# Packing the constant selection matrices into one input and deriving the cross-batch penalty on chip

A Trainium2 kernel in raw Bass, reviewed for correctness before it was run.

## The reference

~~~python
import numpy as np
import jax
import jax.numpy as jnp
def _softmax(x, axis=-1):
    return jax.nn.softmax(x, axis=axis)
def _gelu(x):
    return jax.nn.gelu(x, approximate=True)
def _silu(x):
    return jax.nn.silu(x)
def _sigmoid(x):
    return jax.nn.sigmoid(x)
def _layernorm(x, axis=-1, eps=1e-05):
    m = jnp.mean(x, axis=axis, keepdims=True)
    v = jnp.var(x, axis=axis, keepdims=True)
    return (x - m) / jnp.sqrt(v + eps)
def _scatter_add(tgt, idx, src, axis=0):
    return tgt.at[idx].add(src)
def _segment_sum(src, seg, n):
    return jax.ops.segment_sum(src, seg, n)
kernel_name = 'mk_rec_standalone_d1_rec_r8_511369'
def setup_inputs(seed: int=0):
    np.random.seed(seed)
    _w = jnp.asarray
    def _rec_inputs():
        import jax
        import jax.numpy as jnp
        _rk = jax.random.key(seed)
        r_candidate_news_vector = -0.000392918 + 0.999932 * jax.random.normal(jax.random.fold_in(_rk, 1), (512, 64, 256), jnp.float32)
        r_clicked_news_vector = 2.81802e-05 + 1.00001 * jax.random.normal(jax.random.fold_in(_rk, 2), (512, 64, 256), jnp.float32)
        r_mask_cand = jax.random.bernoulli(jax.random.fold_in(_rk, 3), 0.5074, (512, 64))
        r_mask_hist = jax.random.bernoulli(jax.random.fold_in(_rk, 4), 0.5117, (512, 64))
        return (r_candidate_news_vector, r_clicked_news_vector, r_mask_cand, r_mask_hist)
    r_candidate_news_vector, r_clicked_news_vector, r_mask_cand, r_mask_hist = _rec_inputs()
    def _L0_rec_setup():
        import jax, jax.numpy as jnp
        import numpy as np
        B, C, H, D, HID = (1024, 64, 64, 256, 256)
        key = jax.random.key(seed)
        k1, k2, k3, k4, k5, k6, k7, k8 = jax.random.split(key, 8)
        candidate_news_vector = jax.random.normal(k1, (B, C, D), dtype=jnp.float32)
        clicked_news_vector = jax.random.normal(k2, (B, H, D), dtype=jnp.float32)
        mask_cand = jax.random.randint(k3, (B, C), 0, 2).astype(bool).at[:, 0].set(True)
        mask_hist = jax.random.randint(k4, (B, H), 0, 2).astype(bool).at[:, 0].set(True)
        s1 = 1.0 / np.sqrt(2 * D)
        s2 = 1.0 / np.sqrt(HID)
        W1 = jax.random.uniform(k5, (HID, 2 * D), minval=-s1, maxval=s1, dtype=jnp.float32)
        b1 = jax.random.uniform(k6, (HID,), minval=-s1, maxval=s1, dtype=jnp.float32)
        W2 = jax.random.uniform(k7, (1, HID), minval=-s2, maxval=s2, dtype=jnp.float32)
        b2 = jax.random.uniform(k8, (1,), minval=-s2, maxval=s2, dtype=jnp.float32)
        return {'candidate_news_vector': candidate_news_vector, 'clicked_news_vector': clicked_news_vector, 'mask_cand': mask_cand, 'mask_hist': mask_hist, 'W1': W1, 'b1': b1, 'W2': W2, 'b2': b2}
    _L0_rec_all = _L0_rec_setup()
    _L0_rec_in = {k: v for k, v in _L0_rec_all.items() if k in ('W1', 'b1', 'W2', 'b2')}
    del _L0_rec_all
    return {'r_candidate_news_vector': r_candidate_news_vector, 'r_clicked_news_vector': r_clicked_news_vector, 'r_mask_cand': r_mask_cand, 'r_mask_hist': r_mask_hist, 'L0_rec_W1': _L0_rec_in['W1'], 'L0_rec_b1': _L0_rec_in['b1'], 'L0_rec_W2': _L0_rec_in['W2'], 'L0_rec_b2': _L0_rec_in['b2']}
def reference(r_candidate_news_vector, r_clicked_news_vector, r_mask_cand, r_mask_hist, L0_rec_W1, L0_rec_b1, L0_rec_W2, L0_rec_b2):
    import jax
    import jax.numpy as jnp
    def _L0_rec_ref(candidate_news_vector, clicked_news_vector, mask_cand, mask_hist, W1, b1, W2, b2):
        import jax, jax.numpy as jnp
        import numpy as np
        B, C, H, D, HID = (1024, 64, 64, 256, 256)
        d = candidate_news_vector.shape[-1]
        w2 = W2[0]
        v_c = W1[:, :d].T @ w2
        v_h = W1[:, d:].T @ w2
        bias = jnp.dot(w2, b1) + b2[0]
        scores = jnp.einsum('bcd,d->bc', candidate_news_vector, v_c)[:, :, None] + jnp.einsum('bhd,d->bh', clicked_news_vector, v_h)[:, None, :] + bias
        neg = jnp.finfo(scores.dtype).min
        scores = jnp.where(mask_hist[:, None, :], scores, neg)
        weights = jax.nn.softmax(scores, axis=-1)
        weights = jnp.where(mask_cand[:, :, None], weights, 0.0)
        user_vector = jnp.einsum('bch,bhd->bcd', weights, clicked_news_vector)
        return user_vector
    y = _L0_rec_ref(r_candidate_news_vector, r_clicked_news_vector, r_mask_cand, r_mask_hist, L0_rec_W1, L0_rec_b1, L0_rec_W2, L0_rec_b2)
    return y
_drawn_inputs = setup_inputs
def setup_inputs(seed=0):
    import zlib
    import numpy as np
    out = dict(_drawn_inputs(seed))
    spreads = {}
    factors = {}
    for name, (base, spread) in spreads.items():
        noise = np.random.default_rng([zlib.crc32(name.encode()), seed]).standard_normal(out[name].shape)
        drawn = base * np.exp(spread * noise) if base else spread * noise
        out[name] = jnp.asarray(drawn.astype(out[name].dtype))
    for name, factor in factors.items():
        out[name] = (out[name] * factor).astype(out[name].dtype)
    return out
~~~

## The kernel before

This version passed the check below.

~~~python
from contextlib import ExitStack
import concourse.bass as bass
from concourse import mybir
ALU = mybir.AluOpType
ACT = mybir.ActivationFunctionType
F32 = mybir.dt.float32
U8 = mybir.dt.uint8
BF16 = mybir.dt.bfloat16
AX_X = mybir.AxisListType.X
P = 128
PAIRS = 8
UNROLL = 8
CAND_RING = 4
GROUP = 4
SLACK = 64.0
CAP = 2.0 ** 126
def candidate_attention_kernel(
    nc: bass.Bass,
    cand: bass.AP,
    clicked: bass.AP,
    mask_cand: bass.AP,
    mask_hist: bass.AP,
    w1: bass.AP,
    b1: bass.AP,
    w2: bass.AP,
    b2: bass.AP,
    identity: bass.AP,
    same_parity: bass.AP,
    quarter: bass.AP,
    place_candidate: bass.AP,
    other_batch: bass.AP,
    out: bass.AP,
):
    B, C, D = cand.shape
    H = clicked.shape[1]
    HID = w1.shape[0]
    KT = HID // P
    NPAIR = B // 2
    CHUNKS = NPAIR // PAIRS
    ROUNDS = CHUNKS // UNROLL
    EIGHTH = 2 * C * PAIRS // P
    CONSTS = 5
    MT = NPAIR // P
    GROUPS = PAIRS // GROUP
    QUARTERS = PAIRS // 2
    ROW = D + D // 4
    ONES = 2
    assert 2 * H == P and 2 * C == P and 2 * D == 512 and PAIRS * C == 512
    clicked_v = clicked.rearrange("(k i b) h d -> k (b h) i d", i=PAIRS, b=2)
    out_v = out.rearrange("(k i b) c d -> k (b c) i d", i=PAIRS, b=2)
    cand_v = cand.rearrange("(k n) (q j) d -> k (n q) (j d)", n=2 * PAIRS, j=EIGHTH)
    with ExitStack() as ctx:
        def sb(name, shape, dt=F32):
            return ctx.enter_context(nc.sbuf_tensor(name, shape, dt))
        def ps(name):
            return ctx.enter_context(nc.psum_tensor(name, [P, 512], F32))
        def sem(name):
            return ctx.enter_context(nc.semaphore(name))
        clicked_sb = [sb(f"clicked{u}", [P, PAIRS, ROW]) for u in range(UNROLL)]
        cand_sb = [sb(f"cand{u}", [P, EIGHTH, D]) for u in range(CAND_RING)]
        out_sb = [sb(f"out{u}", [P, PAIRS, D]) for u in range(UNROLL)]
        ident = sb("ident", [P, P])
        parity = sb("parity", [P, P])
        quarter_of = sb("quarter_of", [P, QUARTERS, 1])
        gather = sb("gather", [P, QUARTERS, P])
        neg_place_c = sb("neg_place_c", [P, 2, 8])
        other = sb("other", [P, P])
        ones_row = sb("ones_row", [1, P])
        ones_col = sb("ones_col", [P, 1])
        warm = sb("warm", [1, 1])
        w1_sb = sb("w1_sb", [P, KT, 2 * D])
        w2_sb = sb("w2_sb", [P, KT])
        w2_wide = sb("w2_wide", [P, KT, P])
        b1_sb = sb("b1_sb", [P, KT])
        b2_sb = sb("b2_sb", [1, 1])
        v_sb = sb("v_sb", [P, 2 * D])
        bias_sb = sb("bias_sb", [P, 1])
        hist_u8 = sb("hist_u8", [P, MT, P], U8)
        keep_u8 = sb("keep_u8", [P, MT, P], U8)
        hist_f = sb("hist_f", [P, MT, P])
        keep_f = sb("keep_f", [P, MT, P])
        cap = sb("cap", [P, NPAIR])
        keep = sb("keep", [P, NPAIR])
        product = sb("product", [P, PAIRS, D], BF16)
        s_h = [sb(f"s_h{u}", [P, PAIRS]) for u in range(2)]
        s_hm = [sb(f"s_hm{u}", [P, PAIRS, P // PAIRS]) for u in range(2)]
        s_c = [sb(f"s_c{u}", [P, EIGHTH]) for u in range(2)]
        top = [sb(f"top{u}", [P, 1]) for u in range(2)]
        ceiling = [sb(f"ceiling{u}", [P, 1]) for u in range(2)]
        raw_shift = [sb(f"raw_shift{u}", [P, EIGHTH]) for u in range(2)]
        shift = [sb(f"shift{u}", [P, EIGHTH]) for u in range(2)]
        shift_placed = [sb(f"shift_placed{u}", [P, 2, 8, EIGHTH]) for u in range(2)]
        weights = [sb(f"weights{u}", [P, PAIRS, P]) for u in range(2)]
        inv_sum = [sb(f"inv_sum{n}", [P, GROUP]) for n in range(GROUPS)]
        scale = [sb(f"scale{n}", [P, GROUP]) for n in range(GROUPS)]
        user_ps = ctx.enter_context(nc.psum_tensor("user_ps", [P, GROUP, 512], F32))
        exponent_ps = ps("exponent_ps")
        turned_ps = ps("turned_ps")
        bias_ps = ps("bias_ps")
        clicked_in = [sem(f"clicked_in{u}") for u in range(UNROLL)]
        cand_in = [sem(f"cand_in{u}") for u in range(CAND_RING)]
        stored = [sem(f"stored{u}") for u in range(UNROLL)]
        weights_in = sem("weights_in")
        consts_in = sem("consts_in")
        masks_in = sem("masks_in")
        zeroed = sem("zeroed")
        rows_ready = sem("rows_ready")
        ones_ready = sem("ones_ready")
        gather_ready = sem("gather_ready")
        w2_ready = sem("w2_ready")
        v_ready = sem("v_ready")
        v_copied = sem("v_copied")
        masks_cast = sem("masks_cast")
        masks_turned = sem("masks_turned")
        masks_ready = sem("masks_ready")
        h_dots = sem("h_dots")
        c_dots = sem("c_dots")
        h_masked = sem("h_masked")
        h_turned = sem("h_turned")
        top_found = sem("top_found")
        ceiling_found = sem("ceiling_found")
        shifted = sem("shifted")
        shift_held = sem("shift_held")
        placed = sem("placed")
        exponents = sem("exponents")
        exp_done = sem("exp_done")
        inverted = sem("inverted")
        scale_ready = sem("scale_ready")
        users_ready = sem("users_ready")
        users_taken = sem("users_taken")
        block = ctx.enter_context(nc.Block())
        @block.sync
        def _(sp):
            sp.dma_start(w1_sb[:], w1.rearrange("(p t) n -> p t n", t=KT)).then_inc(weights_in, 16)
            sp.dma_start(w2_sb[:], w2.rearrange("a (p t) -> (a p) t", t=KT)).then_inc(weights_in, 16)
            sp.dma_start(b1_sb[:], b1.rearrange("(p t) -> p t", t=KT)).then_inc(weights_in, 16)
            sp.dma_start(b2_sb[:], b2.rearrange("(a n) -> a n", a=1)).then_inc(weights_in, 16)
            def load_clicked(k, u, again):
                if again:
                    sp.wait_ge(users_ready, GROUPS * (k - UNROLL + 1))
                sp.dma_start(clicked_sb[u][:, :, 0:D], clicked_v[k]).then_inc(clicked_in[u], 16)
            def load_cand(k, u, again):
                if again:
                    sp.wait_ge(c_dots, k - CAND_RING + 1)
                sp.dma_start(cand_sb[u % CAND_RING][:], cand_v[k]).then_inc(cand_in[u % CAND_RING], 16)
            def store(k, u):
                sp.wait_ge(users_taken, PAIRS * (k + 1))
                sp.dma_start(out_v[k], out_sb[u][:]).then_inc(stored[u], 16)
            load_clicked(0, 0, False)
            for flat, mask in ((hist_u8, mask_hist), (keep_u8, mask_cand)):
                sp.dma_start(flat[:], mask.rearrange("(t p b) h -> p t (b h)", p=P, b=2)).then_inc(masks_in, 16)
            sp.dma_start(ident[:], identity).then_inc(consts_in, 16)
            sp.dma_start(parity[:], same_parity).then_inc(consts_in, 16)
            sp.dma_start(quarter_of[:], quarter).then_inc(consts_in, 16)
            sp.dma_start(neg_place_c[:], place_candidate).then_inc(consts_in, 16)
            sp.dma_start(other[:], other_batch).then_inc(consts_in, 16)
            load_cand(0, 0, False)
            for u in range(1, UNROLL):
                load_clicked(u, u, False)
                load_cand(u, u, u >= CAND_RING)
            with sp.Fori(0, ROUNDS - 1) as g:
                for u in range(UNROLL):
                    k = g * UNROLL + u
                    load_clicked(k + UNROLL, u, True)
                    load_cand(k + UNROLL, u, True)
                    store(k, u)
            for u in range(UNROLL):
                store(CHUNKS - UNROLL + u, u)
            for u in range(UNROLL):
                sp.wait_ge(stored[u], 16 * ROUNDS)
        @block.gpsimd
        def _(pool):
            for u in range(2):
                nc.gpsimd.memset(weights[u][:], 0.0).then_inc(zeroed, 1)
            for u in range(UNROLL):
                nc.gpsimd.memset(clicked_sb[u][:, :, D:D + ONES], 1.0).then_inc(ones_ready, 1)
            pool.wait_ge(masks_in, 32)
            nc.gpsimd.tensor_copy(hist_f[:], hist_u8[:]).then_inc(masks_cast, 1)
            nc.gpsimd.tensor_copy(keep_f[:], keep_u8[:]).then_inc(masks_cast, 1)
            pool.wait_ge(consts_in, 16 * CONSTS)
            nc.gpsimd.tensor_tensor(gather[:], parity[:].unsqueeze(1).to_broadcast([P, QUARTERS, P]),
                                    quarter_of[:].to_broadcast([P, QUARTERS, P]), ALU.mult).then_inc(gather_ready, 1)
        @block.vector
        def _(dve):
            nc.vector.memset(ones_row[:], 1.0)
            nc.vector.memset(ones_col[:], 1.0).then_inc(rows_ready, 1)
            dve.wait_ge(weights_in, 64)
            nc.vector.tensor_copy(w2_wide[:], w2_sb[:].unsqueeze(2).to_broadcast([P, KT, P])).then_inc(w2_ready, 1)
            dve.wait_ge(v_ready, 1)
            nc.vector.tensor_copy(v_sb[:, D:2 * D], exponent_ps[:, 0:D]).then_inc(v_copied, 1)
            dve.wait_ge(v_copied, 1)
            def slot_filled(k, u, ring):
                return (k - u % ring) * (16 // ring) + 16
            def clicked_dots(k, u, lo, hi):
                if lo == 0:
                    dve.wait_ge(clicked_in[u], slot_filled(k, u, UNROLL))
                for j in range(lo, hi):
                    last = nc.vector.tensor_tensor_reduce(
                        out=product[:, j, :], in0=clicked_sb[u][:, j, 0:D], in1=v_sb[:, D:2 * D], scale=1.0, scalar=0.0,
                        op0=ALU.mult, op1=ALU.add, accum_out=s_h[u % 2][:, j:j + 1])
                if hi == PAIRS:
                    last.then_inc(h_dots, 1)
            def cand_dots(k, u, lo, hi):
                if lo == 0:
                    dve.wait_ge(cand_in[u % CAND_RING], slot_filled(k, u, CAND_RING))
                rows = cand_sb[u % CAND_RING]
                for j in range(lo, hi):
                    last = nc.vector.tensor_tensor_reduce(
                        out=rows[:, j, :], in0=rows[:, j, :], in1=v_sb[:, 0:D], scale=1.0, scalar=0.0,
                        op0=ALU.mult, op1=ALU.add, accum_out=s_c[u % 2][:, j:j + 1])
                if hi == EIGHTH:
                    last.then_inc(c_dots, 1)
            def mask_scores(k, u):
                dve.wait_ge(h_dots, k + 1)
                wide = [P, PAIRS, P // PAIRS]
                nc.vector.scalar_tensor_tensor(
                    out=s_hm[u % 2][:], in0=s_h[u % 2][:].unsqueeze(2).to_broadcast(wide), scalar=bias_sb[:, 0:1],
                    in1=cap[:, bass.ds(k * PAIRS, PAIRS)].unsqueeze(2).to_broadcast(wide), op0=ALU.add,
                    op1=ALU.min).then_inc(h_masked, 1)
            def batch_top(k, u):
                dve.wait_ge(h_turned, k + 1)
                nc.vector.tensor_reduce(top[u % 2][:], turned_ps[:, 0:P], AX_X, ALU.max).then_inc(top_found, 1)
            def shift_ceiling(k, u):
                dve.wait_ge(top_found, k + 1)
                nc.vector.tensor_scalar(ceiling[u % 2][:], top[u % 2][:], SLACK, None,
                                        ALU.add).then_inc(ceiling_found, 1)
            def row_shift(k, u):
                dve.wait_ge(top_found, k + 1)
                dve.wait_ge(c_dots, k + 1)
                nc.vector.scalar_tensor_tensor(out=raw_shift[u % 2][:], in0=s_c[u % 2][:], scalar=top[u % 2][:, 0:1],
                                               in1=s_c[u % 2][:], op0=ALU.add, op1=ALU.subtract).then_inc(shifted, 1)
            def hold_shift(k, u):
                dve.wait_ge(ceiling_found, k + 1)
                dve.wait_ge(shifted, k + 1)
                nc.vector.tensor_scalar(shift[u % 2][:], raw_shift[u % 2][:], top[u % 2][:, 0:1],
                                        ceiling[u % 2][:, 0:1], ALU.max, ALU.min).then_inc(shift_held, 1)
            def place_shift(k, u):
                dve.wait_ge(shift_held, k + 1)
                nc.vector.tensor_tensor(
                    shift_placed[u % 2][:],
                    neg_place_c[:].unsqueeze(3).to_broadcast([P, 2, 8, EIGHTH]),
                    shift[u % 2][:].unsqueeze(1).unsqueeze(1).to_broadcast([P, 2, 8, EIGHTH]),
                    ALU.mult).then_inc(placed, 1)
            def invert_sums(k, n):
                dve.wait_ge(users_ready, GROUPS * k + n + 1)
                nc.vector.reciprocal(inv_sum[n][:], user_ps[:, :, D]).then_inc(inverted, 1)
            def row_scale(k, n):
                dve.wait_ge(inverted, GROUPS * k + n + 1)
                nc.vector.tensor_tensor(scale[n][:], inv_sum[n][:], keep[:, bass.ds(k * PAIRS + n * GROUP, GROUP)],
                                        ALU.mult).then_inc(scale_ready, 1)
            def set_up_rest():
                dve.wait_ge(v_ready, 2)
                nc.vector.tensor_copy(v_sb[:, 0:D], turned_ps[:, 0:D]).then_inc(v_copied, 1)
                nc.vector.tensor_copy(bias_sb[:], bias_ps[:, 0:1]).then_inc(v_copied, 1)
                dve.wait_ge(masks_turned, 2 * MT)
                nc.vector.tensor_scalar(cap[:], user_ps[:, 0, 0:NPAIR], 0.5, 2.0 * CAP, ALU.subtract,
                                        ALU.mult).then_inc(masks_ready, 1)
                nc.vector.tensor_copy(keep[:], user_ps[:, 1, 0:NPAIR]).then_inc(masks_ready, 1)
                dve.wait_ge(consts_in, 16 * CONSTS)
                dve.wait_ge(v_copied, 3)
                dve.wait_ge(masks_ready, 2)
            def step(k, u, behind, behind2):
                clicked_dots(k, u, 0, 2)
                if behind:
                    row_shift(k - 1, u - 1)
                clicked_dots(k, u, 2, 3)
                if behind:
                    hold_shift(k - 1, u - 1)
                clicked_dots(k, u, 3, 4)
                if behind:
                    place_shift(k - 1, u - 1)
                clicked_dots(k, u, 4, 5)
                if behind2:
                    invert_sums(k - 2, 0)
                clicked_dots(k, u, 5, 6)
                if behind2:
                    row_scale(k - 2, 0)
                clicked_dots(k, u, 6, PAIRS)
                if not behind:
                    set_up_rest()
                cand_dots(k, u, 0, 1)
                mask_scores(k, u)
                cand_dots(k, u, 1, 5)
                batch_top(k, u)
                cand_dots(k, u, 5, 6)
                shift_ceiling(k, u)
                cand_dots(k, u, 6, 7)
                if behind2:
                    invert_sums(k - 2, 1)
                cand_dots(k, u, 7, EIGHTH)
                if behind2:
                    row_scale(k - 2, 1)
            for u in range(UNROLL):
                step(u, u, u >= 1, u >= 2)
            with dve.Fori(1, ROUNDS) as g:
                for u in range(UNROLL):
                    step(g * UNROLL + u, u, True, True)
            row_shift(CHUNKS - 1, 1)
            hold_shift(CHUNKS - 1, 1)
            place_shift(CHUNKS - 1, 1)
            for k in (CHUNKS - 2, CHUNKS - 1):
                for n in range(GROUPS):
                    invert_sums(k, n)
                    row_scale(k, n)
        @block.tensor
        def _(pe):
            pe.wait_ge(w2_ready, 1)
            for t in range(KT):
                last = nc.tensor.matmul(exponent_ps[:, 0:D], w2_wide[:, t, :], w1_sb[:, t, D:2 * D],
                                        start=(t == 0), stop=(t == KT - 1))
            last.then_inc(v_ready, 1)
            for t in range(KT):
                nc.tensor.matmul(turned_ps[:, 0:D], w2_wide[:, t, :], w1_sb[:, t, 0:D],
                                 start=(t == 0), stop=(t == KT - 1))
            for t in range(KT):
                nc.tensor.matmul(bias_ps[:, 0:1], w2_wide[:, t, :], b1_sb[:, t:t + 1], start=(t == 0), stop=False)
            pe.wait_ge(rows_ready, 1)
            nc.tensor.matmul(bias_ps[:, 0:1], ones_row[:], b2_sb[:], start=False, stop=True).then_inc(v_ready, 1)
            pe.wait_ge(consts_in, 16 * CONSTS)
            pe.wait_ge(masks_cast, 2)
            for n, flat in enumerate((hist_f, keep_f)):
                for t in range(MT):
                    nc.tensor.transpose(user_ps[:, n, t * P:(t + 1) * P], flat[:, t, :], ident[:]).then_inc(masks_turned, 1)
            pe.wait_ge(v_copied, 3)
            pe.wait_ge(masks_ready, 2)
            pe.wait_ge(gather_ready, 1)
            def turn_scores(k, u):
                pe.wait_ge(h_masked, k + 1)
                nc.tensor.matmul(turned_ps[:, 0:P], s_hm[u % 2][:].rearrange("p i n -> p (i n)"), ident[:],
                                 start=True, stop=False)
                nc.tensor.matmul(turned_ps[:, 0:P], ident[:], other[:], start=False, stop=True).then_inc(h_turned, 1)
            def spread_exponents(k, u, again):
                if again:
                    pe.wait_ge(exp_done, k)
                nc.tensor.matmul(exponent_ps[:], ident[:], s_hm[u % 2][:, :, 0:1].to_broadcast([P, PAIRS, C]),
                                 start=True, stop=False)
                pe.wait_ge(placed, k + 1)
                for r in range(QUARTERS):
                    last = nc.tensor.matmul(exponent_ps[:, r * 2 * C:(r + 1) * 2 * C], gather[:, r, :],
                                            shift_placed[u % 2][:].rearrange("p i q j -> p (i q j)"),
                                            start=False, stop=(r == QUARTERS - 1))
                last.then_inc(exponents, 1)
            def products(k, u, n, banks_used=True):
                pe.wait_ge(exp_done, k + 1)
                for b in range(GROUP):
                    i = n * GROUP + b
                    if banks_used:
                        pe.wait_ge(users_taken, PAIRS * k + i - GROUP + 1)
                    last = nc.tensor.matmul(user_ps[:, b, 0:D + ONES], weights[u % 2][:, i, :],
                                            clicked_sb[u][:, i, 0:D + ONES], start=True, stop=True)
                last.then_inc(users_ready, 1)
            def step(k, u, behind1, behind2, behind3):
                if behind2:
                    products(k - 2, (u - 2) % UNROLL, 0, behind3)
                if behind1:
                    spread_exponents(k - 1, u - 1, behind2)
                turn_scores(k, u)
                if behind2:
                    products(k - 2, (u - 2) % UNROLL, 1)
            pe.wait_ge(ones_ready, UNROLL)
            for u in range(UNROLL):
                step(u, u, u >= 1, u >= 2, u >= 3)
            with pe.Fori(1, ROUNDS) as g:
                for u in range(UNROLL):
                    step(g * UNROLL + u, u, True, True, True)
            products(CHUNKS - 2, UNROLL - 2, 0)
            spread_exponents(CHUNKS - 1, UNROLL - 1, True)
            products(CHUNKS - 2, UNROLL - 2, 1)
            products(CHUNKS - 1, UNROLL - 1, 0)
            products(CHUNKS - 1, UNROLL - 1, 1)
        @block.scalar
        def _(act):
            def exponentials(k, u):
                act.wait_ge(exponents, k + 1)
                e = exponent_ps[:].rearrange("p (i c) -> p i c", c=C)
                nc.scalar.activation(weights[u % 2][0:H, :, 0:C], e[0:H], ACT.Exp)
                nc.scalar.activation(weights[u % 2][H:P, :, C:2 * C], e[H:P], ACT.Exp).then_inc(exp_done, 1)
            def take_users(k, u, n, again):
                act.wait_ge(scale_ready, GROUPS * k + n + 1)
                if again is not None and n == 0:
                    act.wait_ge(stored[u], again)
                for b in range(GROUP):
                    nc.scalar.activation(out_sb[u][:, n * GROUP + b, :], user_ps[:, b, 0:D], ACT.Copy,
                                         scale=scale[n][:, b:b + 1]).then_inc(users_taken, 1)
            act.wait_ge(rows_ready, 1)
            nc.scalar.activation(warm[:], ones_col[0:1, :], ACT.Exp)
            act.wait_ge(zeroed, 2)
            exponentials(0, 0)
            def step(k, u, again, last=False):
                take_users(k, u, 0, again)
                if not last:
                    exponentials(k + 1, u + 1)
                take_users(k, u, 1, again)
            for u in range(UNROLL):
                step(u, u, None)
            with act.Fori(1, ROUNDS - 1) as g:
                for u in range(UNROLL):
                    step(g * UNROLL + u, u, 16 * g)
            for u in range(UNROLL):
                step((ROUNDS - 1) * UNROLL + u, u, 16 * (ROUNDS - 1), u == UNROLL - 1)
_INS = ["r_candidate_news_vector", "r_clicked_news_vector", "r_mask_cand", "r_mask_hist",
        "L0_rec_W1", "L0_rec_b1", "L0_rec_W2", "L0_rec_b2"]
def _placements():
    import numpy as np
    p = np.arange(P)
    ident = np.eye(P, dtype=np.float32)
    parity = (((p[:, None] // 8) % 2) == (p[None, :] // 64)).astype(np.float32)
    quarter = (p[:, None, None] // 32 == np.arange(4)[None, :, None]).astype(np.float32)
    place_c = -((p[:, None, None] // 16 % 2 == np.arange(2)[None, :, None])
                & (p[:, None, None] % 8 == np.arange(8)[None, None, :])).astype(np.float32)
    other = -CAP * (((p[:, None] // 8) % 2) != (p[None, :] // 64)).astype(np.float32)
    return {"identity": ident, "same_parity": parity, "quarter": quarter, "place_candidate": place_c, "other_batch": other}
def kernel(**inputs):
    import numpy as np
    import concourse.bacc as bacc
    from concourse import mybir as _mybir
    from concourse.bass_utils import run_bass_kernel_spmd
    nc = bacc.Bacc("TRN2", target_bir_lowering=False, num_devices=1)
    arrays, args = {}, []
    for name, a in [(n, inputs[n]) for n in _INS] + list(_placements().items()):
        a = np.ascontiguousarray(a)
        arrays[f"in_{name}_dram"] = a
        args.append(nc.dram_tensor(f"in_{name}_dram", a.shape, _mybir.dt.from_np(a.dtype), kind="ExternalInput").ap())
    shape = inputs["r_candidate_news_vector"].shape
    args.append(nc.dram_tensor("out_0_dram", shape, F32, kind="ExternalOutput").ap())
    candidate_attention_kernel(nc, *args)
    r = run_bass_kernel_spmd(nc, [arrays], core_ids=[0])
    return r.results[0]["out_0_dram"]
~~~

## The change

The five constant inputs (identity, parity, quarter, candidate placement, other-batch penalty) become one `[128, 276]` tensor named `selections`, loaded by a single DMA into `selection_sb`. Its columns are sliced into the views `ident`, `parity`, `quarter_of` and `neg_place_c`. The penalty matrix `other` is no longer loaded; GpSimd computes it from `parity` as `(parity - 1) * CAP` right after building `gather`. The aim is fewer start-up DMAs and less HBM traffic, with the steady-state pipeline unchanged.

~~~diff
--- before.py
+++ after.py
@@ -23,13 +23,9 @@
     w1: bass.AP,
     b1: bass.AP,
     w2: bass.AP,
     b2: bass.AP,
-    identity: bass.AP,
-    same_parity: bass.AP,
-    quarter: bass.AP,
-    place_candidate: bass.AP,
-    other_batch: bass.AP,
+    selections: bass.AP,
     out: bass.AP,
 ):
     B, C, D = cand.shape
     H = clicked.shape[1]
@@ -38,9 +34,8 @@
     NPAIR = B // 2
     CHUNKS = NPAIR // PAIRS
     ROUNDS = CHUNKS // UNROLL
     EIGHTH = 2 * C * PAIRS // P
-    CONSTS = 5
     MT = NPAIR // P
     GROUPS = PAIRS // GROUP
     QUARTERS = PAIRS // 2
     ROW = D + D // 4
@@ -58,13 +53,14 @@
             return ctx.enter_context(nc.semaphore(name))
         clicked_sb = [sb(f"clicked{u}", [P, PAIRS, ROW]) for u in range(UNROLL)]
         cand_sb = [sb(f"cand{u}", [P, EIGHTH, D]) for u in range(CAND_RING)]
         out_sb = [sb(f"out{u}", [P, PAIRS, D]) for u in range(UNROLL)]
-        ident = sb("ident", [P, P])
-        parity = sb("parity", [P, P])
-        quarter_of = sb("quarter_of", [P, QUARTERS, 1])
+        selection_sb = sb("selection_sb", [P, 2 * P + QUARTERS + 16])
+        ident = selection_sb[:, 0:P]
+        parity = selection_sb[:, P:2 * P]
+        quarter_of = selection_sb[:, 2 * P:2 * P + QUARTERS]
+        neg_place_c = selection_sb[:, 2 * P + QUARTERS:].rearrange("p (i q) -> p i q", i=2)
         gather = sb("gather", [P, QUARTERS, P])
-        neg_place_c = sb("neg_place_c", [P, 2, 8])
         other = sb("other", [P, P])
         ones_row = sb("ones_row", [1, P])
         ones_col = sb("ones_col", [P, 1])
         warm = sb("warm", [1, 1])
@@ -148,13 +144,9 @@
                 sp.dma_start(out_v[k], out_sb[u][:]).then_inc(stored[u], 16)
             load_clicked(0, 0, False)
             for flat, mask in ((hist_u8, mask_hist), (keep_u8, mask_cand)):
                 sp.dma_start(flat[:], mask.rearrange("(t p b) h -> p t (b h)", p=P, b=2)).then_inc(masks_in, 16)
-            sp.dma_start(ident[:], identity).then_inc(consts_in, 16)
-            sp.dma_start(parity[:], same_parity).then_inc(consts_in, 16)
-            sp.dma_start(quarter_of[:], quarter).then_inc(consts_in, 16)
-            sp.dma_start(neg_place_c[:], place_candidate).then_inc(consts_in, 16)
-            sp.dma_start(other[:], other_batch).then_inc(consts_in, 16)
+            sp.dma_start(selection_sb[:], selections).then_inc(consts_in, 16)
             load_cand(0, 0, False)
             for u in range(1, UNROLL):
                 load_clicked(u, u, False)
                 load_cand(u, u, u >= CAND_RING)
@@ -176,11 +168,12 @@
                 nc.gpsimd.memset(clicked_sb[u][:, :, D:D + ONES], 1.0).then_inc(ones_ready, 1)
             pool.wait_ge(masks_in, 32)
             nc.gpsimd.tensor_copy(hist_f[:], hist_u8[:]).then_inc(masks_cast, 1)
             nc.gpsimd.tensor_copy(keep_f[:], keep_u8[:]).then_inc(masks_cast, 1)
-            pool.wait_ge(consts_in, 16 * CONSTS)
-            nc.gpsimd.tensor_tensor(gather[:], parity[:].unsqueeze(1).to_broadcast([P, QUARTERS, P]),
-                                    quarter_of[:].to_broadcast([P, QUARTERS, P]), ALU.mult).then_inc(gather_ready, 1)
+            pool.wait_ge(consts_in, 16)
+            nc.gpsimd.tensor_tensor(gather[:], parity.unsqueeze(1).to_broadcast([P, QUARTERS, P]),
+                                    quarter_of.unsqueeze(2).to_broadcast([P, QUARTERS, P]), ALU.mult).then_inc(gather_ready, 1)
+            nc.gpsimd.tensor_scalar(other[:], parity, 1.0, CAP, ALU.subtract, ALU.mult).then_inc(gather_ready, 1)
         @block.vector
         def _(dve):
             nc.vector.memset(ones_row[:], 1.0)
             nc.vector.memset(ones_col[:], 1.0).then_inc(rows_ready, 1)
@@ -237,9 +230,9 @@
             def place_shift(k, u):
                 dve.wait_ge(shift_held, k + 1)
                 nc.vector.tensor_tensor(
                     shift_placed[u % 2][:],
-                    neg_place_c[:].unsqueeze(3).to_broadcast([P, 2, 8, EIGHTH]),
+                    neg_place_c.unsqueeze(3).to_broadcast([P, 2, 8, EIGHTH]),
                     shift[u % 2][:].unsqueeze(1).unsqueeze(1).to_broadcast([P, 2, 8, EIGHTH]),
                     ALU.mult).then_inc(placed, 1)
             def invert_sums(k, n):
                 dve.wait_ge(users_ready, GROUPS * k + n + 1)
@@ -255,9 +248,9 @@
                 dve.wait_ge(masks_turned, 2 * MT)
                 nc.vector.tensor_scalar(cap[:], user_ps[:, 0, 0:NPAIR], 0.5, 2.0 * CAP, ALU.subtract,
                                         ALU.mult).then_inc(masks_ready, 1)
                 nc.vector.tensor_copy(keep[:], user_ps[:, 1, 0:NPAIR]).then_inc(masks_ready, 1)
-                dve.wait_ge(consts_in, 16 * CONSTS)
+                dve.wait_ge(consts_in, 16)
                 dve.wait_ge(v_copied, 3)
                 dve.wait_ge(masks_ready, 2)
             def step(k, u, behind, behind2):
                 clicked_dots(k, u, 0, 2)
@@ -315,25 +308,25 @@
             for t in range(KT):
                 nc.tensor.matmul(bias_ps[:, 0:1], w2_wide[:, t, :], b1_sb[:, t:t + 1], start=(t == 0), stop=False)
             pe.wait_ge(rows_ready, 1)
             nc.tensor.matmul(bias_ps[:, 0:1], ones_row[:], b2_sb[:], start=False, stop=True).then_inc(v_ready, 1)
-            pe.wait_ge(consts_in, 16 * CONSTS)
+            pe.wait_ge(consts_in, 16)
             pe.wait_ge(masks_cast, 2)
             for n, flat in enumerate((hist_f, keep_f)):
                 for t in range(MT):
-                    nc.tensor.transpose(user_ps[:, n, t * P:(t + 1) * P], flat[:, t, :], ident[:]).then_inc(masks_turned, 1)
+                    nc.tensor.transpose(user_ps[:, n, t * P:(t + 1) * P], flat[:, t, :], ident).then_inc(masks_turned, 1)
             pe.wait_ge(v_copied, 3)
             pe.wait_ge(masks_ready, 2)
-            pe.wait_ge(gather_ready, 1)
+            pe.wait_ge(gather_ready, 2)
             def turn_scores(k, u):
                 pe.wait_ge(h_masked, k + 1)
-                nc.tensor.matmul(turned_ps[:, 0:P], s_hm[u % 2][:].rearrange("p i n -> p (i n)"), ident[:],
+                nc.tensor.matmul(turned_ps[:, 0:P], s_hm[u % 2][:].rearrange("p i n -> p (i n)"), ident,
                                  start=True, stop=False)
-                nc.tensor.matmul(turned_ps[:, 0:P], ident[:], other[:], start=False, stop=True).then_inc(h_turned, 1)
+                nc.tensor.matmul(turned_ps[:, 0:P], ident, other[:], start=False, stop=True).then_inc(h_turned, 1)
             def spread_exponents(k, u, again):
                 if again:
                     pe.wait_ge(exp_done, k)
-                nc.tensor.matmul(exponent_ps[:], ident[:], s_hm[u % 2][:, :, 0:1].to_broadcast([P, PAIRS, C]),
+                nc.tensor.matmul(exponent_ps[:], ident, s_hm[u % 2][:, :, 0:1].to_broadcast([P, PAIRS, C]),
                                  start=True, stop=False)
                 pe.wait_ge(placed, k + 1)
                 for r in range(QUARTERS):
                     last = nc.tensor.matmul(exponent_ps[:, r * 2 * C:(r + 1) * 2 * C], gather[:, r, :],
@@ -399,26 +392,25 @@
             for u in range(UNROLL):
                 step((ROUNDS - 1) * UNROLL + u, u, 16 * (ROUNDS - 1), u == UNROLL - 1)
 _INS = ["r_candidate_news_vector", "r_clicked_news_vector", "r_mask_cand", "r_mask_hist",
         "L0_rec_W1", "L0_rec_b1", "L0_rec_W2", "L0_rec_b2"]
-def _placements():
+def _selections():
     import numpy as np
     p = np.arange(P)
-    ident = np.eye(P, dtype=np.float32)
-    parity = (((p[:, None] // 8) % 2) == (p[None, :] // 64)).astype(np.float32)
-    quarter = (p[:, None, None] // 32 == np.arange(4)[None, :, None]).astype(np.float32)
-    place_c = -((p[:, None, None] // 16 % 2 == np.arange(2)[None, :, None])
-                & (p[:, None, None] % 8 == np.arange(8)[None, None, :])).astype(np.float32)
-    other = -CAP * (((p[:, None] // 8) % 2) != (p[None, :] // 64)).astype(np.float32)
-    return {"identity": ident, "same_parity": parity, "quarter": quarter, "place_candidate": place_c, "other_batch": other}
+    ident = np.eye(P)
+    parity = p[:, None] // 8 % 2 == p[None, :] // 64
+    quarter = p[:, None] // 32 == np.arange(PAIRS // 2)[None, :]
+    n = np.arange(16)[None, :]
+    place = (p[:, None] // 16 % 2 == n // 8) & (p[:, None] % 8 == n % 8)
+    return np.concatenate([ident, parity, quarter, -1.0 * place], axis=1).astype(np.float32)
 def kernel(**inputs):
     import numpy as np
     import concourse.bacc as bacc
     from concourse import mybir as _mybir
     from concourse.bass_utils import run_bass_kernel_spmd
     nc = bacc.Bacc("TRN2", target_bir_lowering=False, num_devices=1)
     arrays, args = {}, []
-    for name, a in [(n, inputs[n]) for n in _INS] + list(_placements().items()):
+    for name, a in [(n, inputs[n]) for n in _INS] + [("selections", _selections())]:
         a = np.ascontiguousarray(a)
         arrays[f"in_{name}_dram"] = a
         args.append(nc.dram_tensor(f"in_{name}_dram", a.shape, _mybir.dt.from_np(a.dtype), kind="ExternalInput").ap())
     shape = inputs["r_candidate_news_vector"].shape
~~~

## The check

The check is the build for the chip, then a run in the instruction-level simulator with its race detector on. The run must end, and the outputs must be finite and agree with the reference within bounds. The ways it can end:

A. it passes
B. a data race: two accesses to the same memory (SBUF, PSUM or DRAM) that nothing orders, a PSUM bank conflict among them
C. a semaphore race: a wait that different increments can meet, or an increment or clear that is not ordered with a wait and can change what the wait sees
D. deadlock or hang: instructions wait on each other for ever, whether the build finds the cycle, the simulator stops, or the run times out
E. NaN or inf turns up in an output or on the way
F. wrong values: finite, but they differ from the reference by more than the check allows
G. a read of memory that was never written or still holds another tile's data, or an access out of bounds
H. the build refuses the kernel: no space, an operand or instruction that the hardware rules do not allow, or a check of the builder such as low-precision accumulation
I. the chip stops the program with an error

## The review, before the run

**Semaphore counts around the constants.** `consts_in` now receives one increment, from `sp.dma_start(selection_sb[:], selections).then_inc(consts_in, 16)`. All three waits (pool, vector, tensor) moved from `16 * CONSTS` to 16, and no use of `CONSTS` is left. Sixteen is the full count of the only DMA on that semaphore, so meeting the wait means every byte has landed.

**`other`, the place that deserves the least trust.**
- It changes from a DMA destination to a GpSimd output.
- Its only reader is the second matmul of `turn_scores`. PE passes `pe.wait_ge(gather_ready, 2)` before any `step`.
- `gather_ready` gets exactly two increments, one from the `gather` product and one from the new `tensor_scalar`. The wait therefore needs both, in whichever order they complete. Leaving it at 1 would have been a race, but it was raised.
- The new instruction reads `parity`, which came by DMA after `pool.wait_ge(consts_in, 16)`. It neither reads nor writes `gather`, and the product does not touch `other`, so here the eight cores need no order between these two instructions.
- All operands are in SBUF, as GpSimd requires.

**Value of `other`.** Parity 1 gives (1−1)·2^126 = 0, and parity 0 gives −2^126 exactly. The old table held −0.0 where this holds +0.0, which is harmless in the sum. A masked score of −2^126 plus −2^126 gives −2^127, still finite, as before.

**Column layout.**
- The host concatenates 128 + 128 + 4 + 16 = 276 columns. The tile is `2 * P + QUARTERS + 16` = 276.
- The views start at 0, 128, 256 and 260, in the same order as the concatenation.
- `place` uses `n // 8` and `n % 8`, and `rearrange("p (i q) -> p i q", i=2)` recovers index 8i + q, matching the old `[P, 2, 8]` table.
- Operator precedence in `parity` and `place` gives the old truth tables. Mixed bool and float64 promote, and the result is cast to float32.

**Access patterns.**
- Every view keeps the partition in dim 0, stepping one 276-element row, with unit step inside. Starts are multiples of 4 bytes.
- `quarter_of.unsqueeze(2)` replaces the old trailing size-1 dimension, so the broadcast to `[P, 4, P]` is the same.
- The views are already APs, and every former `ident[:]`, `parity[:]`, `quarter_of[:]` and `neg_place_c[:]` was changed to match.

**Other readers.** DVE reads `neg_place_c` first in `place_shift`, from step 1 on. `set_up_rest` in step 0 has already waited on `consts_in`. PE reads `ident` in the mask transposes after its own wait. Nothing writes `selection_sb` again, so no reuse hazard exists.

**Deadlock.** The constant DMA is issued before the first SP wait, which is `load_cand(4, ...)` on `c_dots`. Pool waits only on `masks_in` and `consts_in`, both fed by DMAs issued earlier. PE waiting for two Pool instructions therefore cannot close a cycle.

**Space.** The four old tiles took 512 + 512 + 16 + 64 = 1104 bytes per partition, and the new one takes 276·4 = 1104. The total stays near 211,000 bytes against about 212,992 usable, so a tight fit is no tighter.

**Call order.** `args` is the eight inputs, then `selections`, then `out`, which matches the new signature.

**Unchanged parts.** The ring waits, the PSUM hand-offs through `users_taken`, `exp_done` and `h_turned`, the accumulation groups and the store counts are untouched by the diff. Nothing in them relied on the removed DMAs.

**Residual doubt.** The builder must accept a two-op `tensor_scalar` on GpSimd and an open-ended slice followed by `rearrange`. The same positional signature is already used on VectorE for `cap`, and the slice is ordinary indexing.

A 94%, B 1%, C 0.5%, D 0.5%, E 0.5%, F 1%, G 0.5%, H 2%, I 0%.

Forecast: A

## The result

The version passed the check.

## Which parts matter

Each of these was run through the same check:

- the change without its part at lines 323 to 335 (from `nc.tensor.transpose(user_ps[:, n, t * P:(t + 1) * P], flat[:, t, :], i`) of the kernel before: failed with a data race ("RaceCondition: Single-core race (core 0) / READ(other) without proper synchronization with prior op WRITE(other) which is Pool instruction #19, but this READ is only synchronized with Pool instructions through #18. / Prior Instruction I-303 :  PL TensorScalarPtr out=[dt.float32@other_set:[[128, 128], [1, 128]]] in=[dt.float32@selection_sb_set+128:[[276, 128], [1, 128]], 1, 85070591730234620000000000000000000000] op0=AluOpType.subtract reverse0=False op1=AluOpType.mult reverse1=False apply_transpose=False is_tensor_scalar_addr=False is_scalar_tensor_tenso")

## Why

**`other` from write to read.** Before the change, `other` was filled by DMA and covered by `consts_in`. Now GpSimd writes it with `nc.gpsimd.tensor_scalar(other[:], parity, 1.0, CAP, ALU.subtract, ALU.mult).then_inc(gather_ready, 1)`. PE reads it in `nc.tensor.matmul(turned_ps[:, 0:P], ident, other[:], start=False, stop=True)`.

The only thing that orders the two is `pe.wait_ge(gather_ready, 2)`, passed once before the first `step`. `gather_ready` is raised exactly twice, once by the `gather` product and once by this instruction, so 2 requires both. After that `other` is never written again, so one wait serves every trip.

The slip would have been to keep `pe.wait_ge(gather_ready, 1)`. The run without lines 323 to 335 puts that old wait back, along with the `[:]` on PE's uses of `ident`. It failed with a data race: "READ(other) without proper synchronization with prior op WRITE(other) which is Pool instruction #19, but this READ is only synchronized with Pool instructions through #18". The wait on `consts_in` does not help, since it covers only the DMA that feeds `parity`.

**Input of that instruction.** `pool.wait_ge(consts_in, 16)` stands before both GpSimd operations. One DMA raises the semaphore by 16, so the wait means all of `selection_sb` has landed. With `CONSTS = 5` and `16 * CONSTS` left in place the count of 80 could never be reached and the waiter would hang (not run). The new instruction reads `parity`, not `gather`, and writes only `other`, which the product does not touch, so here it needs no order after the product.

**Columns and strides.** The host joins 128 + 128 + 4 + 16 columns. The views start at 0, 128, 256 and 260 of the 276-wide tile. The tool message prints the input as `selection_sb_set+128:[[276, 128], [1, 128]]`, which is the intended `parity` view. A different order in `np.concatenate` would have put the wrong data in the views with no ordering fault (not run). `rearrange("p (i q) -> p i q", i=2)` agrees with `n // 8` and `n % 8` on the host.

**Value.** Parity 1 gives 0 and parity 0 gives −2^126. The message shows the immediates 1 and 85070591730234620000000000000000000000, which is 2^126, with subtract then multiply. A masked score is already −2^126 through `cap`, and the sum −2^127 is finite in fp32.

**No cycle.** The SP queue issues the selections DMA before its first wait, `c_dots` in `load_cand(4, ...)`. In the first step DVE reaches `batch_top`, which needs `h_turned`, which needs `gather_ready` at 2. That rests on `masks_in` and `consts_in` alone, both fed by DMAs already issued.

**What stays open.** Only one part was left out and run. The need for the other edits rests on the counts above. Because the left-out part also restored `ident[:]` and the run still reached the race detector, removing `[:]` from `ident` on PE was not what made the kernel build. Nothing shows whether the start-up became faster.

## On a chip

Nothing shown is a run on a chip, so timing and the exact bits of the GpSimd subtract and multiply there are open. The hand-over itself should carry across: the Trainium skill's GPSIMD Engine Reference says a Pool instruction completes only when all eight cores are done, and the code puts the increment on the instruction that writes `other`.

## The review in hindsight

The forecast was right, and the deciding step was to treat `other` as a buffer whose producer had moved from a DMA queue to GpSimd. The review named it as the place deserving least trust, found its only reader, counted two increments against `pe.wait_ge(gather_ready, 2)`, and wrote "Leaving it at 1 would have been a race, but it was raised." The run with that part left out reported exactly that race.

The `parity` offset of 128, the row of 276 elements and the value 2^126 that it worked out also appear in the tool message. Its remaining doubt, whether the builder accepts a two-op `tensor_scalar` on GpSimd and the open-ended slice, was settled by the pass.

One check was lighter than it could have been. The deadlock paragraph says PE's longer wait cannot close a cycle, but does not mention that `c_dots` for the first chunk itself depends on `h_turned` and so on `gather_ready`. Following that chain gives the same conclusion.

## What to carry to other kernels

When a buffer stops being loaded by DMA and is computed on an engine instead, find every reader and check that it is ordered after the new producer, as here by a wait on the producer's semaphore; the old DMA wait no longer covers it. If the new producer shares a semaphore with an earlier instruction, the readers' threshold must rise with the number of increments. Here the old threshold of 1 was reported as a race on `other`, and 2 passed.
